# A change to a kernel

A Trainium2 kernel in raw Bass. Each change is traced through the code before it is run; then its result is given, and at the end why.

## The inputs

From the reference program:

~~~python
kernel_name = 'mk_xattn_ffn_d1_seqx_r2_7bd3d2'
~~~

The reference program's inputs, by name, type and shape:

~~~text
x: float32 [4, 1024, 1024]
ctx_2048: float32 [4, 1024, 1024]
mask_BxS2_ik0: int32 [4, 1024]
L0_xattn_Wq: float32 [1024, 1024]
L0_xattn_bq: float32 [1024]
L0_xattn_Wk: float32 [1024, 1024]
L0_xattn_bk: float32 [1024]
L0_xattn_Wv: float32 [1024, 1024]
L0_xattn_bv: float32 [1024]
L0_xattn_Wo: float32 [1024, 1024]
L0_xattn_bo: float32 [1024]
L0_xattn_ln_gamma: float32 [1024]
L0_xattn_ln_beta: float32 [1024]
L0_xattn_residual_scale: float32 []
L0_ffn_gate_weight: float32 [64, 1024]
L0_ffn_w_gate: float32 [64, 1024, 384]
L0_ffn_w_up: float32 [64, 1024, 384]
L0_ffn_w_down: float32 [64, 384, 1024]
~~~

## The kernel

This version passes the check below. Parts that the changes do not touch are left out, as marked.

~~~python
from contextlib import ExitStack
import math
import numpy as np
import concourse.bass as bass
from concourse import mybir
F32, F32R = mybir.dt.float32, mybir.dt.float32r
I32, U32 = mybir.dt.int32, mybir.dt.uint32
ALU, ACT, AX = mybir.AluOpType, mybir.ActivationFunctionType, mybir.AxisListType
P = 128
HD = 64
HALF = 512
TOPK = 8
# ... lines 13 to 27 left out
    def sem(self, name):
        self.sems.append(self.nc.alloc_semaphore(f"{self.name}_{name}"))
        return self.sems[-1]
# ... lines 31 to 41 left out
def projections_pass(nc, ctxT, x, wkT, wvT, wqT, bk, bv, bq, xnst, kst, vst, qst):
    H, T = ctxT.shape
    C = H // P
    NB = T // HALF
    NH = H // HD
# ... lines 47 to 49 left out
    HV = H // HALF
    K, V, Q = range(3)
    STORES = (4, 1, 4)
    with ExitStack() as st:
# ... lines 54 to 63 left out
        stats, mv = s.sb("stats", [P, 2, HV, 6]), s.sb("mv", [P, 2, 2])
        std, rstd, eps = s.sb("std", [P, 2, 1]), s.sb("rstd", [P, 2, 1]), s.sb("eps", [P, 1])
# ... lines 66 to 69 left out
        x_in, xn_stored = [s.sem(f"x_in{b}") for b in range(2)], [s.sem(f"xn_stored{b}") for b in range(2)]
# ... lines 71 to 81 left out
        def blocks(eng, body):
            for p in (K, V, Q):
                body(p, 0, 0)
                with eng.Fori(0, NB // 2 - 1) as i:
# ... lines 86 to 124 left out
        with nc.Block() as block:
# ... lines 126 to 161 left out
            def _(sp):
                for k in range(PIECES):
                    load_weights(sp, K, 0, k)
                def load_x(j, jb):
                    sp.dma_start(xin[:, jb], x[bass.ds(j * P, P), :]).then_inc(x_in[jb], 16)
# ... lines 167 to 186 left out
                def body(p, t2, b):
                    for g in range(ROUNDS):
                        store(p, t2, b, g)
                        if p == K and g % 2 == 0:
                            j, jb = norm_tile(t2, b, g), g // 2 % 2
                            sp.wait_ge(xn_done, j + 1)
                            sp.sem_inc(sp_passed, 1)
# ... lines 194 to 252 left out
            def _(dve):
# ... lines 254 to 267 left out
                def evacuate(p, t2, b, g):
                    n, q = number(p, t2, b) * ROUNDS + g, g % 2
                    if p == V:
                        dve.wait_ge(product_done, n + 1)
                        nc.vector.tensor_tensor(v32[:, q], acc[:, g % BANKS], bias_v[:, columns(g // LN)], ALU.add).then_inc(v32_done, 1)
# ... lines 273 to 277 left out
                    nc.vector.scalar_tensor_tensor(
                        out=o_lo[:, q], in0=acc[:, g % BANKS], scalar=(bias_k if p == K else bias_q)[:, g:g + 1], in1=f32(o_hi[:, q]),
                        op0=ALU.add, op1=ALU.subtract).then_inc(o_lo_done, 1)
                def layernorm(t2, b, g):
                    j, jb = norm_tile(t2, b, g), g // 2 % 2
                    dve.wait_ge(x_in[jb], 16 * (LN // 2 * (2 * t2 + b) + g // 4 + 1))
                    for h in range(HV):
                        nc.vector.bn_stats(stats[:, jb, h], xin[:, jb, columns(h)]).then_inc(stats_done, 1)
                    dve.wait_ge(stats_done, HV * (j + 1))
                    dve.sem_inc(dve_passed, 1)
                    nc.vector.bn_aggr(mv[:, jb], stats[:, jb]).then_inc(mv_done, 1)
                    dve.wait_ge(std_done, j + 1)
                    nc.vector.reciprocal(rstd[:, jb], std[:, jb]).then_inc(rstd_done, 1)
# ... lines 291 to 293 left out
                    nc.vector.tensor_scalar(by_quarter(xn[:, jb]), in_chunks(xin[:, jb]), mv[:, jb, 0:1], rstd[:, jb],
                                            ALU.subtract, ALU.mult).then_inc(xn_done, 1)
# ... lines 296 to 344 left out
def attention_pass(nc, kst, qst, vst, mask, ctxst, sums, rsums, B, S, woT, w_first, wo_hi, wo_lo, x, c_raw, r_t, x_t):
    NHB = kst.shape[0]
    NH, C, HV = NHB // B, S // P, S // HALF
    NPAIR = NHB // 2
    with ExitStack() as st:
# ... lines 350 to 356 left out
        H = NH * HD
# ... lines 358 to 380 left out
        with nc.Block() as block:
            @block.sync
            def _(sp):
# ... lines 384 to 416 left out
                for bt in range(B):
                    if bt:
                        load(0, bt, NH // 2 - 1, bt - 1)
                    with sp.Fori(1, NH // 2) as i:
# ... lines 421 to 424 left out
                for b in range(2):
                    sp.dma_start(x_t[:, b], x[b * P:(b + 1) * P, :]).then_inc(first_in, 16)
# ... lines 427 to 444 left out
            def pairs(eng, body):
                n = NH // 2
                body(0, 0, 0, True)
                for bt in range(B):
# ... lines 449 to 452 left out
                    elif n - 1 > first:
                        with eng.Fori(first, n - 1) as i:
# ... lines 455 to 457 left out
            def _(pe):
                def scores(pair, u):
# ... lines 460 to 465 left out
                    for h in range(HV):
# ... lines 467 to 470 left out
                def values(pair, u, first):
# ... lines 472 to 477 left out
                    for h in range(HV):
# ... lines 479 to 522 left out
            def _(dve):
# ... lines 524 to 538 left out
                    nc.vector.memset(f32(v[:, b, :, z:z + HD]), float(np.float32(1.0 + 1e-8)))
                    last = nc.vector.memset(f32(v[:, b, :, z + 2 * HD:z + 3 * HD]), 0.0)
                last.then_inc(const_ready, 1)
                dve.wait_ge(mask_in, 16)
                nc.vector.tensor_copy(m32[:], m_int[:]).then_inc(m_done, 1)
                dve.wait_ge(m_done, 1)
                nc.vector.tensor_scalar(m32[:], m32[:], 0.5, math.exp(CLIP), ALU.is_gt, ALU.mult).then_inc(m_done, 1)
                dve.wait_ge(m_done, 2)
                nc.vector.tensor_scalar(upper[:], m32[:], math.exp(-CLIP), None, ALU.max).then_inc(upper_ready, 1)
                dve.wait_ge(upper_ready, 1)
                clip(0, 0, 0)
                def weight_low(c, k):
                    dve.wait_ge(w_hi_done, c * WP + k + 1)
                    cols = slice(k * WCOL, (k + 1) * WCOL)
                    nc.vector.tensor_tensor(wo_lo[:, c, cols], w_raw[c][:, cols], f32(wo_hi[:, c, cols]), ALU.subtract).then_inc(w_lo_done, 1)
                def invert(bt):
                    dve.wait_ge(sums_in, 16 * (bt + 1))
                    if bt:
                        dve.wait_ge(inverses_stored, 16 * bt)
                    nc.vector.reciprocal(rsums_t[:], sums_t[:]).then_inc(inverted, 1)
                def body(pair, bt, next_bt, first, i=None):
                    for u in range(U):
                        n = pair * U + u
                        if u + 1 < U:
                            clip(n + 1, u + 1, bt)
                        elif next_bt is not None:
                            clip(n + 1, 0, next_bt)
                        low(n, u)
                        if u == 2 and not first:
                            context(pair - 1, 1)
                        if u == C + 2:
                            context(pair, 0)
                        if bt == SPLIT_AT and u % WP == 2:
                            weight_low(i, u // WP)
                        if bt and i == NH // 2 - 1 and u == 5:
                            invert(bt - 1)
                pairs(dve, body)
                context(NPAIR - 1, 1)
def directory(E):
    n_at, base_at, last_at, pairs_at, row_at = 0, E, 2 * E, 2 * E + 1, 2 * E + 2
    return n_at, base_at, last_at, pairs_at, row_at
def table_regions(E):
    return E + 4
def output_pass(nc, ctxst, sums, rsums, w_hi, w_lo, c_raw, r_t, x_t, bo, gamma, beta, rscale, x, gateT, acc, h2st, table, dir_sb, raw_first, w_first):
    H, T = ctxst.shape
    C, NT, E, HV = H // P, T // P, gateT.shape[1], H // HALF
    NCOL = 3
    n_at, base_at, last_at, pairs_at, row_at = directory(E)
    with ExitStack() as st:
        s = Scope(nc, st, "out")
        cn = s.sb("cn", [P, 2, C, P])
        sums_t, rsums_t = s.sb("sums_t", [P, P]), s.sb("rsums_t", [P, P])
        c_hi, c_lo = s.sb("c_hi", [P, 2, C, P], F32R), s.sb("c_lo", [P, 2, C, P], F32R)
        d, x1, h2 = s.sb("d", [P, 2, H]), s.sb("x1", [P, 2, H]), s.sb("h2", [P, 2, H])
        shift = s.sb("shift", [P, 1])
        scaled, h2T = s.sb("scaled", [P, H]), s.sb("h2T", [P, C, P])
        gamma_sb, beta_sb, gate_sb = s.sb("gamma", [P, H]), s.sb("beta", [P, H]), s.sb("gate", [P, C, E])
        bo_row = s.sb("bo_row", [1, H])
        bo_rows = s.sb("bo_rows", [P, H], F32R)
        HI_ROW, LO_ROW = slice(0, 1), slice(32, 33)
        rs_raw, rs_sb, eps = s.sb("rs_raw", [P, 1]), s.sb("rs", [P, 1]), s.sb("eps", [P, 1])
        ident, ones, before = s.sb("ident", [P, P]), s.sb("ones", [P, P]), s.sb("before", [P, P])
        ones_rows = s.sb("ones_rows", [P, P], F32R)
        stats, mv, std, rstd = s.sb("stats", [P, 2, HV, 6]), s.sb("mv", [P, 2, 2]), s.sb("std", [P, 2, 1]), s.sb("rstd", [P, 2, 1])
        logits, top, top_i, top_f, diff = s.sb("logits", [P, E]), s.sb("top", [P, TOPK]), s.sb("top_i", [P, TOPK], U32), s.sb("top_f", [P, TOPK]), s.sb("diff", [P, TOPK])
        e8, esum, rsum, iota_e, rowbase = s.sb("e8", [P, TOPK]), s.sb("esum", [P, 1]), s.sb("rsum", [P, 1]), s.sb("iota_e", [P, E]), s.sb("rowbase", [P, E])
        onehot, prod = s.sb("onehot", [P, 2, TOPK, E]), s.sb("prod", [P, TOPK, E])
        mask, seen = s.sb("mask", [P, 2, E]), s.sb("seen", [P, 2, E])
        token, slot_f, slot = s.sb("token", [P, 1]), s.sb("slot_f", [P, TOPK]), s.sb("slot", [P, 2, TOPK], I32)
        row_e, record = s.sb("row_e", [P, E]), s.sb("record", [P, 2, TOPK, 2])
        fill, zeros = s.sb("fill", [P, P, 2]), s.sb("zeros", [P, P])
        tile_id, cmp, started = s.sb("tile_id", [P, NCOL]), s.sb("cmp", [P, NCOL, E]), s.sb("started", [P, NCOL])
        first_of, row_f, row_i = s.sb("first_of", [P, NCOL]), s.sb("row_f", [P, NCOL]), s.sb("row_i", [P, NCOL], I32)
        cnt, tiles_i, tiles_f, upto, base, total_i, pairs_f, odd = s.sb("cnt", [P, E]), s.sb("tiles_i", [P, E], I32), s.sb("tiles_f", [P, E]), s.sb("upto", [P, E]), s.sb("base", [P, E]), s.sb("total_i", [P, 1], I32), s.sb("pairs_f", [P, 1]), s.sb("odd", [P, 1])
        o = s.ps("o", [P, 2, H])
        tps, lps, pps = s.ps("tps", [P, C, P]), s.ps("lps", [P, HALF]), s.ps("pps", [P, HALF])
        sums_in, inverted, inverses_stored = s.sem("sums_in"), s.sem("inverted"), s.sem("inverses_stored")
        c_in, x_in = [s.sem(f"c_in{i}") for i in range(2)], [s.sem(f"x_in{i}") for i in range(2)]
        consts_in, small_in, set_up, filled = s.sem("consts_in"), s.sem("small_in"), s.sem("set_up"), s.sem("filled")
        bo_zeroed, masks_ready, rs_ready, bo_ready, fill_ready = s.sem("bo_zeroed"), s.sem("masks_ready"), s.sem("rs_ready"), s.sem("bo_ready"), s.sem("fill_ready")
# ... lines 619 to 624 stand in the diff
        pool_passed, dve_passed = s.sem("pool_passed"), s.sem("dve_passed")
        seen_ready, seen_done = s.sem("seen_ready"), s.sem("seen_done")
        count_done, dir_step, dir_done, dir_stored = s.sem("count_done"), s.sem("dir_step"), s.sem("dir_done"), s.sem("dir_stored")
        raw_first_in = s.sem("raw_first_in")
        ctx_v = ctxst.rearrange("(c p) t -> p c t", p=P)
        last_batch = slice(NT - P // (H // HD), NT)
        REGIONS = table_regions(E)
        FILLS = REGIONS * REGION // (P * P)
        CONSTS = 2 + C
        def known(v):
            return isinstance(v, int)
        def tiles(eng, body):
            body(0, 0, 0, True, True, False, False, False)
            body(1, 1, 0, True, True, True, False, False)
            body(2, 0, 1, True, True, True, True, False)
            body(3, 1, 1, True, True, True, True, True)
            with eng.Fori(2, NT // 2 - 1) as h:
                body(2 * h, 0, h, True, True, True, True, True)
                body(2 * h + 1, 1, h, True, True, True, True, True)
            n = NT // 2
            body(NT - 2, 0, n - 1, True, True, True, True, True)
            body(NT - 1, 1, n - 1, True, False, True, True, True)
            body(NT, 0, n, False, False, True, True, True)
            body(NT + 1, 1, n, False, False, False, True, True)
            body(NT + 2, 0, n + 1, False, False, False, False, True)
        with nc.Block() as block:
            @block.sync
            def _(sp):
                def load_context(i, b):
                    sp.dma_start(c_raw[:, b], ctx_v[:, :, bass.ds(i * P, P)]).then_inc(c_in[b], 16)
                    for k in range(2):
                        src = rsums[bass.ds(i, 1)].rearrange("o (c k) n -> k c (o n)", k=2)[k].partition_broadcast(HD)
                        sp.dma_start(r_t[k * HD:(k + 1) * HD, b], src).then_inc(c_in[b], 16)
                def load_x(i, b):
                    sp.dma_start(x_t[:, b], x[bass.ds(i * P, P), :]).then_inc(x_in[b], 16)
                for b in range(2):
                    sp.sem_inc(c_in[b], 48)
                    sp.sem_inc(x_in[b], 16)
                sp.dma_start(sums_t[:], sums[last_batch].rearrange("k h n -> (k h) n")).then_inc(sums_in, 16)
                sp.wait_ge(cn_done, 1)
                load_context(2, 0)
                sp.wait_ge(inverted, 1)
                sp.dma_start(rsums[last_batch].rearrange("k h n -> (k h) n"), rsums_t[:]).then_inc(inverses_stored, 16)
                sp.wait_ge(inverses_stored, 16)
                def body(i, b, more_context, more):
                    if more_context:
                        sp.wait_ge(cn_done, i + 2)
                        load_context(i + 3, 1 - b)
                    sp.wait_ge(x1_done, i + 1)
                    if more:
                        load_x(i + 2, b)
                    sp.dma_start(acc[bass.ds(i * P, P), :], x1[:, b]).then_inc(stored[b], 16)
                    sp.wait_ge(h2_done, i + 1)
                    sp.dma_start(h2st[bass.ds(i * P, P), :], h2[:, b]).then_inc(stored[b], 16)
                for raw, src in zip(raw_first, w_first):
                    sp.dma_start(raw[:], src[0].rearrange("(c p) i -> p c i", p=P)).then_inc(raw_first_in, 16)
                with sp.Fori(0, NT // 2 - 2) as h:
                    body(2 * h, 0, True, True)
                    body(2 * h + 1, 1, True, True)
                body(NT - 4, 0, True, True)
                body(NT - 3, 1, False, True)
                body(NT - 2, 0, False, False)
                body(NT - 1, 1, False, False)
                for b in range(2):
                    sp.wait_ge(stored[b], 32 * (NT // 2))
                sp.wait_ge(raw_first_in, 32)
                sp.wait_ge(dir_done, 1)
                for k in range(NCOL):
                    at = row_at + 1 + k * P
                    sp.dma_start(dir_sb[0:1, at:at + P].rearrange("o (p q) -> o p q", q=1), row_i[:, k:k + 1]).then_inc(dir_stored, 16)
                sp.wait_ge(dir_stored, 16 * NCOL)
            @block.gpsimd
            def _(pool):
                nc.gpsimd.memset(f32(bo_rows[:]), 0.0).then_inc(bo_zeroed, 1)
                nc.gpsimd.memset(ident[:], 0.0).then_inc(set_up, 1)
                nc.gpsimd.memset(before[:], 1.0).then_inc(set_up, 1)
                nc.gpsimd.memset(ones[:], 1.0).then_inc(masks_ready, 1)
                nc.gpsimd.memset(f32(ones_rows[:]), 1.0).then_inc(masks_ready, 1)
                nc.gpsimd.memset(fill[:], 0.0).then_inc(set_up, 1)
                nc.gpsimd.memset(zeros[:], 0.0).then_inc(fill_ready, 1)
                pool.wait_ge(set_up, 3)
                nc.gpsimd.affine_select(out=ident[:], in_=ident[:], compare_op=ALU.not_equal, fill=1.0, base=0,
                                        pattern=[[-1, P]], channel_multiplier=1).then_inc(masks_ready, 1)
                nc.gpsimd.affine_select(out=before[:], in_=before[:], compare_op=ALU.is_gt, fill=0.0, base=0,
                                        pattern=[[1, P]], channel_multiplier=-1).then_inc(masks_ready, 1)
                nc.gpsimd.iota(iota_e[:], pattern=[[1, E]], base=0, channel_multiplier=0,
                               allow_small_or_imprecise_dtypes=True).then_inc(masks_ready, 1)
                nc.gpsimd.iota(token[:], pattern=[[0, 1]], base=0, channel_multiplier=1,
                               allow_small_or_imprecise_dtypes=True).then_inc(masks_ready, 1)
                nc.gpsimd.iota(tile_id[:], pattern=[[P, NCOL]], base=0, channel_multiplier=1,
                               allow_small_or_imprecise_dtypes=True).then_inc(masks_ready, 1)
                nc.gpsimd.iota(fill[:].bitcast(I32)[:, :, 0], pattern=[[1, P]], base=T, channel_multiplier=0).then_inc(fill_ready, 1)
                for dst, src in ((gamma_sb, row_broadcast(gamma, H)), (beta_sb, row_broadcast(beta, H))):
                    pool.dma_start(dst[:], src).then_inc(consts_in, 16)
                gate_rows = gateT.rearrange("(c s a) e -> c a s e", s=G, a=W)
                for c in range(C):
                    rows = slice(c % G * W, (c % G + 1) * W)
                    pool.dma_start(gate_sb[rows].rearrange("a (s h) e -> a h s e", s=G)[:, c // G], gate_rows[c]).then_inc(consts_in, 16)
                pool.wait_ge(fill_ready, 2)
                for k in range(FILLS):
                    rows = table[k * P * P:(k + 1) * P * P, :].rearrange("(p r) w -> p (r w)", p=P)
                    pool.dma_start(rows, fill[:].rearrange("p r w -> p (r w)")).then_inc(filled, 16)
                for dst in (acc, h2st):
                    for k in range(C):
                        pool.dma_start(dst[T:T + P, k * P:(k + 1) * P], zeros[:]).then_inc(filled, 16)
                pool.wait_ge(filled, 16 * (FILLS + 2 * C))
                def scatter(j, b):
                    pool.wait_ge(slot_done, j + 1)
                    pool.sem_inc(pool_passed, 1)
                    for k in range(TOPK):
# ... lines 735 to 743 stand in the diff
            def _(pe):
                def product(i, b, h):
                    if h == 0:
                        pe.wait_ge(c_lo_done, i + 1)
                        if not (known(i) and i < 2):
                            pe.wait_ge(d_done, i - 1)
                    first = known(i) and i == 0 and h == 0
                    cols = slice(h * HALF, (h + 1) * HALF)
                    for c in range(C):
                        nc.tensor.matmul(o[:, b, cols], c_hi[:, b, c], w_hi[:, c, cols], start=(c == 0), stop=False)
                        nc.tensor.matmul(o[:, b, cols], c_hi[:, b, c], w_lo[:, c, cols], start=False, stop=False)
                        nc.tensor.matmul(o[:, b, cols], c_lo[:, b, c], w_hi[:, c, cols], start=False, stop=False)
                    if first:
                        pe.wait_ge(bo_ready, 2)
                        pe.wait_ge(masks_ready, 7)
                    nc.tensor.matmul(o[:, b, cols], ones_rows[:], bo_rows[:, cols], start=False, stop=True).then_inc(gemm_done, 1)
                def transpose(j, b):
                    pe.wait_ge(h2_done, j + 1)
                    for c in range(C):
                        last = nc.tensor.transpose(tps[:, c], h2[:, b, c * P:(c + 1) * P], ident[:])
                    last.then_inc(t_done, 1)
                def logits_of(j):
                    if known(j) and j < 1:
                        pe.wait_ge(consts_in, 16 * CONSTS)
                    else:
                        pe.wait_ge(diff_done, j)
                    pe.wait_ge(h2T_done, j + 1)
                    for c in range(C):
                        last = nc.tensor.matmul(lps[:, 0:E], h2T[:, c], gate_sb[:, c], start=(c == 0), stop=(c == C - 1))
                    last.then_inc(logits_done, 1)
                def positions(j, b):
                    pe.wait_ge(mask_done, j + 1)
                    nc.tensor.matmul(pps[:, 0:E], before[:], mask[:, b], start=True, stop=False)
                    nc.tensor.matmul(pps[:, 0:E], ones[:], seen[:, b], start=False, stop=True).then_inc(pos_done, 1)
                def body(i, b, n, gemm, more, norm, router, slots):
                    if router:
                        transpose(i - 2, b)
                    if gemm:
                        product(i, b, 0)
                    if slots:
                        positions(i - 3, 1 - b)
                    if router:
                        logits_of(i - 2)
                    if gemm:
                        for h in range(1, HV):
                            product(i, b, h)
                tiles(pe, body)
                pe.wait_ge(slot_done, NT)
                nc.tensor.matmul(pps[:, 0:E], ones[:], seen[:, NT % 2], start=True, stop=True).then_inc(count_done, 1)
            @block.scalar
            def _(act):
                act.dma_start(bo_row[:], bo).then_inc(small_in, 16)
                act.dma_start(rs_raw[:], rscale.broadcast_to([P, 1])).then_inc(small_in, 16)
                act.wait_ge(cn_done, 1)
                nc.scalar.copy(c_hi[:, 0], cn[:, 0]).then_inc(c_hi_done, 1)
                act.wait_ge(small_in, 32)
                act.wait_ge(bo_zeroed, 1)
                nc.scalar.copy(bo_rows[HI_ROW], bo_row[:]).then_inc(bo_ready, 1)
                act.wait_ge(rs_ready, 2)
                def root(j, k):
                    act.wait_ge(mv_ready, 2 * j + k + 1)
                    nc.scalar.activation(std[:, k], mv[:, k, 1:2], ACT.Sqrt, bias=eps[:]).then_inc(std_ready, 1)
                def body(i, b, n, gemm, more, norm, router, slots):
                    if router:
                        act.wait_ge(t_done, i - 1)
                        nc.scalar.copy(h2T[:], tps[:]).then_inc(h2T_done, 1)
                    if norm:
                        root(i - 1, 0)
                    if more:
                        act.wait_ge(cn_done, i + 2)
                        if not (known(i) and i < 1):
                            act.wait_ge(gemm_done, HV * i)
                        nc.scalar.copy(c_hi[:, 1 - b], cn[:, 1 - b]).then_inc(c_hi_done, 1)
                    if norm:
                        root(i - 1, 1)
                        act.wait_ge(shift_done, i)
                        if not (known(i) and i < 3):
                            act.wait_ge(t_done, i - 2)
                        nc.scalar.activation(by_quarter(h2[:, 1 - b]), in_chunks(x1[:, 1 - b]), ACT.Identity, bias=shift[:],
                                             scale=rstd[:, 1]).then_inc(h2_done, 1)
                    if router:
                        act.wait_ge(diff_done, i - 1)
                        nc.scalar.activation(e8[:], diff[:], ACT.Exp, accum_out=esum[:]).then_inc(e8_done, 1)
                    if gemm:
                        act.wait_ge(gemm_done, HV * i + HV)
                        if not (known(i) and i < 2):
                            act.wait_ge(x1_done, i - 1)
                        nc.scalar.activation(d[:, b], o[:, b], ACT.Copy, scale=rs_sb[:]).then_inc(d_done, 1)
                tiles(act, body)
            @block.vector
            def _(dve):
                def divide(b, n):
                    dve.wait_ge(c_in[b], 48 * (n + 1))
                    nc.vector.tensor_tensor(cn[:, b], c_raw[:, b], r_t[:, b], ALU.mult).then_inc(cn_done, 1)
                def context_low(i, b):
                    dve.wait_ge(c_hi_done, i + 1)
# ... lines 840 to 846 stand in the diff
                    dve.wait_ge(norm_step, NORM_STEPS * i + at + HV)
                    carry_wait()
                    nc.vector.bn_aggr(mv[:, k], stats[:, k]).then_inc(mv_ready, 1)
                    meanwhile()
                    dve.wait_ge(std_ready, 2 * i + k + 1)
                    nc.vector.reciprocal(rstd[:, k], std[:, k]).then_inc(norm_step, 1)
                    dve.wait_ge(norm_step, NORM_STEPS * i + at + HV + 1)
                def normalize(i, b, nth, more):
                    dve.wait_ge(d_done, i + 1)
                    moments(i, 0, d[:, b], 0, (lambda: divide(b, nth)) if more else (lambda: None))
# ... lines 857 to 871 stand in the diff
                    nc.vector.tensor_tensor(row_e[:], pps[:, 0:E], rowbase[:], ALU.add).then_inc(slot_step, 1)
                def slot_products(j, b):
                    dve.wait_ge(slot_step, 3 * j + 1)
                    nc.vector.tensor_tensor(prod[:], onehot[:, b], row_e[:].unsqueeze(1).broadcast_to([P, TOPK, E]), ALU.mult).then_inc(slot_step, 1)
                def slot_sums(j, b):
                    dve.wait_ge(slot_step, 3 * j + 2)
                    nc.vector.tensor_reduce(slot_f[:], prod[:], AX.X, ALU.add).then_inc(slot_step, 1)
                def slot_numbers(j, b):
                    dve.wait_ge(slot_step, 3 * j + 3)
                    nc.vector.tensor_copy(slot[:, b], slot_f[:]).then_inc(slot_done, 1)
                ROUTE_STEPS = 6
                def route(j, b, done_before, before):
                    def step(k):
                        dve.wait_ge(route_step, ROUTE_STEPS * j + k)
                    dve.wait_ge(logits_done, j + 1)
                    nc.vector.tensor_copy(logits[:], lps[:, 0:E]).then_inc(route_step, 1)
                    if before:
                        slot_rows(*before)
                    step(1)
                    carry_wait()
                    nc.vector.max(top[:], logits[:]).then_inc(route_step, 1)
                    if before:
                        slot_products(*before)
                    step(2)
                    carry_wait()
                    nc.vector.max_index(top_i[:], top[:], logits[:]).then_inc(route_step, 1)
                    nc.vector.tensor_scalar(diff[:], top[:], top[:, 0:1], None, ALU.subtract).then_inc(diff_done, 1)
                    if before:
                        slot_sums(*before)
                    step(3)
                    nc.vector.tensor_copy(top_f[:], top_i[:]).then_inc(route_step, 1)
                    if before:
                        slot_numbers(*before)
                    step(4)
                    nc.vector.tensor_tensor(onehot[:, b], top_f[:].unsqueeze(2).broadcast_to([P, TOPK, E]),
                                            iota_e[:].unsqueeze(1).broadcast_to([P, TOPK, E]), ALU.is_equal).then_inc(route_step, 1)
                    step(5)
                    nc.vector.tensor_reduce(mask[:, b], onehot[:, b].rearrange("p k e -> p e k"), AX.X, ALU.add).then_inc(mask_done, 1)
                    dve.wait_ge(mask_done, j + 1)
                    if not (known(j) and j < 1):
                        dve.wait_ge(pos_done, j)
                    nc.vector.tensor_tensor(seen[:, 1 - b], seen[:, b], mask[:, b], ALU.add).then_inc(seen_done, 1)
                    dve.wait_ge(seen_done, j + 1)
                    dve.wait_ge(e8_done, j + 1)
                    nc.vector.reciprocal(rsum[:], esum[:]).then_inc(route_step, 1)
                    step(6)
                    dve.wait_ge(scattered[b], 16 * TOPK * done_before)
                    nc.vector.tensor_scalar(record[:, b, :, 1], e8[:], rsum[:], None, ALU.mult).then_inc(record_done, 1)
                    nc.vector.tensor_copy(record[:].bitcast(I32)[:, b, :, 0], token[:].broadcast_to([P, TOPK])).then_inc(record_done, 1)
                    dve.wait_ge(record_done, 3 * j + 2)
                    nc.vector.tensor_scalar(token[:], token[:], float(P), None, ALU.add).then_inc(record_done, 1)
                divide(0, 0)
                nc.vector.memset(eps[:], EPS).then_inc(rs_ready, 1)
                nc.vector.memset(seen[:, 0], 0.0).then_inc(seen_ready, 1)
                context_low(0, 0)
                dve.wait_ge(sums_in, 16)
                nc.vector.reciprocal(rsums_t[:], sums_t[:]).then_inc(inverted, 1)
                dve.wait_ge(small_in, 32)
                nc.vector.tensor_scalar(rs_sb[:], rs_raw[:], 0.0, RES_SCALE_MAX, ALU.max, ALU.min).then_inc(rs_ready, 1)
                dve.wait_ge(bo_ready, 1)
                nc.vector.tensor_tensor(bo_rows[LO_ROW], bo_row[:], f32(bo_rows[HI_ROW]), ALU.subtract).then_inc(bo_ready, 1)
                dve.wait_ge(masks_ready, 7)
                nc.vector.tensor_scalar(rowbase[:], iota_e[:], float(REGION), float(REGION), ALU.mult, ALU.add).then_inc(seen_ready, 1)
                dve.wait_ge(seen_ready, 2)
                dve.wait_ge(consts_in, 16 * CONSTS)
                def body(i, b, n, gemm, more, norm, router, slot):
                    if norm:
                        normalize(i - 1, 1 - b, n + b, more)
                    elif more:
                        divide(1 - b, n + b)
                        context_low(i + 1, 1 - b)
                    before = (i - 3, 1 - b) if slot else None
                    if router:
                        route(i - 2, b, n - 1, before)
                    elif slot:
                        for part in (slot_rows, slot_products, slot_sums, slot_numbers):
                            part(*before)
                tiles(dve, body)
                steps = [0]
                def step(instruction):
# ... lines 952 to 955 left out
                step(nc.vector.tensor_scalar(cnt[:], pps[:, 0:E], float(P - 1), None, ALU.add))
# ... lines 957 to 960 left out
                step(nc.vector.tensor_tensor_scan(upto[:], ones[:, 0:E], tiles_f[:], 0.0, ALU.mult, ALU.add))
                step(nc.vector.tensor_tensor(base[:], upto[:], tiles_f[:], ALU.subtract))
                last = slice(E - 1, E)
                step(nc.vector.tensor_scalar(pairs_f[:], upto[:, last], 1.0, None, ALU.add))
# ... lines 965 to 967 left out
                step(nc.vector.tensor_scalar(odd[:], pairs_f[:], 2.0, None, ALU.mult))
                step(nc.vector.tensor_tensor(odd[:], odd[:], upto[:, last], ALU.subtract))
                step(nc.vector.tensor_tensor(tiles_f[:, last], tiles_f[:, last], odd[:], ALU.add))
                step(nc.vector.tensor_tensor(upto[:, last], upto[:, last], odd[:], ALU.add))
                step(nc.vector.tensor_tensor(cmp[:], base[:].unsqueeze(1).broadcast_to([P, NCOL, E]),
                                             tile_id[:].unsqueeze(2).broadcast_to([P, NCOL, E]), ALU.is_le))
                step(nc.vector.tensor_reduce(started[:], cmp[:], AX.X, ALU.add))
                step(nc.vector.tensor_tensor(cmp[:], cmp[:], base[:].unsqueeze(1).broadcast_to([P, NCOL, E]), ALU.mult))
                step(nc.vector.tensor_reduce(first_of[:], cmp[:], AX.X, ALU.max))
                step(nc.vector.tensor_tensor(row_f[:], tile_id[:], first_of[:], ALU.subtract))
                step(nc.vector.tensor_scalar(row_f[:], row_f[:], float(P), None, ALU.mult))
                step(nc.vector.tensor_scalar(started[:], started[:], float(REGION), None, ALU.mult))
                step(nc.vector.tensor_tensor(row_f[:], row_f[:], started[:], ALU.add))
# ... lines 981 to 983 left out
                step(nc.vector.tensor_scalar(dir_sb[0:1, last_at:last_at + 1], upto[0:1, E - 1:E], -1.0, None, ALU.add))
                step(nc.vector.tensor_copy(dir_sb[0:1, pairs_at:pairs_at + 1], pairs_f[0:1, :]))
                nc.vector.memset(dir_sb[0:1, row_at:row_at + 1], 0).then_inc(dir_done, 1)
def experts_pass(nc, h2st, table, dir_sb, raw_first, w_gate, w_up, w_down, acc):
    E, H, I = w_gate.shape
    C, CI, HV = H // P, I // P, H // HALF
# ... lines 990 to 992 left out
    with ExitStack() as st:
# ... lines 994 to 1013 left out
        ready, zeroed, pool_passed, sp_passed = s.sem("ready"), s.sem("zeroed"), s.sem("pool_passed"), s.sem("sp_passed")
# ... lines 1015 to 1032 left out
        def experts(eng, body):
            with eng.Fori(0, E // 2 - 1) as h:
# ... lines 1035 to 1038 left out
        def expert_tiles(eng, e, first_tile, tile):
# ... lines 1040 to 1042 left out
            with eng.If(n > 1):
                with eng.Fori(1, n) as j:
                    tile(base + j)
        with nc.Block() as block:
            @block.sync
            def _(sp):
# ... lines 1049 to 1053 left out
                for loaded in raw_in[:2]:
                    sp.sem_inc(loaded, 16)
# ... lines 1056 to 1066 left out
                def tile(h, t, before):
                    sp.wait_ge(hidden_done, t + 2)
                    sp.sem_inc(sp_passed, 1)
# ... lines 1070 to 1072 left out
                    sp.sem_inc(y_free, 1)
                    record(rec_s[:, before], t - 1, rec_s_in[before])
                    sp.wait_ge(rows_done, t + 4)
                    sp.sem_inc(sp_passed, 1)
# ... lines 1077 to 1079 left out
                with sp.Fori(1, pairs) as h:
# ... lines 1081 to 1083 left out
                sp.sem_inc(y_free, 1)
                record(rec_s[:, 1], last_tile, rec_s_in[1])
                sp.wait_ge(rec_w_in, 16 * last_tile + 32)
                sp.sem_inc(sp_passed, 1)
                sp.wait_ge(rec_g_in, 16 * G * last_tile + 5 * 16 * G)
                sp.sem_inc(sp_passed, 1)
                sp.wait_ge(gathered, 16 * G * last_tile + 4 * 16 * G)
                sp.sem_inc(sp_passed, 1)
                sp.wait_ge(added[1], 16 * pairs + 16)
                sp.sem_inc(sp_passed, 1)
                sp.wait_ge(added[0], 16 * pairs)
                sp.sem_inc(sp_passed, 1)
            @block.gpsimd
            def _(pool):
# ... lines 1098 to 1103 left out
                def gather(t):
                    pool.wait_ge(turned_done, t)
                    pool.sem_inc(pool_passed, 1)
                    pool.wait_ge(rows_done, t + 1)
                    pool.sem_inc(pool_passed, 1)
# ... lines 1109 to 1112 left out
                def add(h, t, b):
                    pool.wait_ge(rec_s_in[b], 16 * (h + 1))
                    if b == 0 or not (isinstance(h, int) and h == 0):
                        pool.sem_inc(pool_passed, 1)
                        pool.wait_ge(added[1 - b], 16 * (h + 1 - b))
                    pool.sem_inc(pool_passed, 1)
                    pool.wait_ge(y_done, t + 3)
                    pool.sem_inc(pool_passed, 1)
                    nc.gpsimd.indirect_dma_start(
                        out=acc[:, :], out_offset=bass.IndirectOffsetOnAxis(ap=rec_s[:, b].bitcast(I32)[:, 0:1], axis=0),
                        in_=y[:, b], in_offset=None, compute_op=ALU.add).then_inc(added[b], 16)
# ... lines 1124 to 1128 left out
                def two_tiles(h):
                    gather(2 * h + 3)
                    add(h, 2 * h - 1, 1)
                    gather(2 * h + 4)
                    add(h, 2 * h, 0)
                two_tiles(0)
                with pool.Fori(1, pairs) as h:
                    two_tiles(h)
                add(pairs, last_tile, 1)
            @block.tensor
            def _(pe):
                pe.sem_inc(hT_done, 1)
                pe.wait_ge(ready, 1)
                def down(t, b):
                    pe.wait_ge(hT_lo_done, t + 2)
                    pe.wait_ge(y_done, t + 2)
                    for h in range(HV):
# ... lines 1146 to 1175 left out
                pe.sem_inc(gu_done, 1)
                down(last_tile, (E - 1) % 2)
            @block.scalar
            def _(act):
# ... lines 1180 to 1197 left out
                def load_down(e):
                    act.wait_ge(w_lo_done, PIECES * (e - 1) + PIECES)
                    act.sem_inc(act_passed, 1)
# ... lines 1201 to 1213 left out
                def first_tile(t, e, b, more):
# ... lines 1215 to 1223 left out
                    if more:
                        load_gate_up(e + 1, 0)
                        load_gate_up(e + 1, 1)
                act.sem_inc(y_done, 1)
# ... lines 1228 to 1243 left out
            def _(dve):
# ... lines 1245 to 1252 left out
                def token_rows(t):
# ... lines 1254 to 1256 left out
                    nc.vector.tensor_scalar(rows[:], rec_g[:].bitcast(I32)[:, :, 0], float(G), group[:], ALU.mult, ALU.add).then_inc(rows_done, 1)
# ... lines 1258 to 1262 left out
                def tile(t, e=None, b=None):
# ... lines 1264 to 1267 left out
                    nc.vector.scalar_tensor_tensor(out=hidden[:], in0=hidden[:], scalar=rec_w[:, 1:2], in1=up_ps[:, 0:I],
                                                   op0=ALU.mult, op1=ALU.mult).then_inc(hidden_done, 1)
# ... lines 1270 to 1280 left out
                dve.sem_inc(hidden_done, 1)
                dve.sem_inc(hT_lo_done, 1)
# ... lines 1283 to 1303 left out
def cross_attention_and_experts(nc, x, ctxT, mask, wqT, bq, wkT, bk, wvT, bv, woT, bo, gamma, beta, rscale,
                                gateT, w_gate, w_up, w_down, out):
    H, T = ctxT.shape
    B, E = mask.shape[1], w_gate.shape[0]
    S, NH = T // B, H // HD
# ... lines 1309 to 1314 left out
    I = w_gate.shape[2]
    projections_pass(nc, ctxT, x, wkT, wvT, wqT, bk, bv, bq, xnst, kst, vst, qst)
    with ExitStack() as first_st:
# ... lines 1318 to 1321 left out
        with ExitStack() as st:
            ahead = Scope(nc, st, "ahead")
            wo_hi, wo_lo = ahead.sb("wo_hi", [P, H // P, H], F32R), ahead.sb("wo_lo", [P, H // P, H], F32R)
            c_raw, r_t, x_t = ahead.sb("c_raw", [P, 2, H // P, P]), ahead.sb("r_t", [P, 2, H // P, P]), ahead.sb("x_t", [P, 2, H])
            wo_raw = raw[:].rearrange("p (c n) -> p c n", n=H)
            attention_pass(nc, kst, qst, vst, mask, ctxst, sums, rsums, B, S, woT, wo_raw, wo_hi, wo_lo, x, c_raw, r_t, x_t)
            output_pass(nc, ctxst, sums, rsums, wo_hi, wo_lo, c_raw, r_t, x_t, bo, gamma, beta, rscale, x, gateT, out, h2st, table, dir_sb, raw_first, (w_gate, w_up))
        experts_pass(nc, h2st, table, dir_sb, raw_first, w_gate, w_up, w_down, out)
def kernel(**inputs):
# ... lines 1331 to 1334 left out
    B, S, H = x.shape
    T = B * S
# ... lines 1337 to 1364 left out
~~~

## The check

Each version is built for the chip and then run in the instruction-level simulator with its race detector on. The run must end, and the outputs must be finite and agree with the reference within bounds. A version can fail by a data race, a semaphore race, a deadlock, NaN or inf, wrong values, a read of memory that it has not written, or a refusal by the build. The simulator fills memory that was never written with NaN and refuses most reads of bytes that still belong to an earlier tile.

## Change 1, to the kernel above

~~~diff
--- before.py
+++ after.py
@@ -619,6 +619,7 @@
         cn_done, c_hi_done, c_lo_done, gemm_done, d_done = s.sem("cn_done"), s.sem("c_hi_done"), s.sem("c_lo_done"), s.sem("gemm_done"), s.sem("d_done")
         norm_step, mv_ready, std_ready, x1_done, h2_done = s.sem("norm_step"), s.sem("mv_ready"), s.sem("std_ready"), s.sem("x1_done"), s.sem("h2_done")
         shift_done = s.sem("shift_done")
+        xb_done = s.sem("xb_done")
         t_done, h2T_done, logits_done, diff_done, e8_done = s.sem("t_done"), s.sem("h2T_done"), s.sem("logits_done"), s.sem("diff_done"), s.sem("e8_done")
         route_step, mask_done, record_done, pos_done, slot_step, slot_done = s.sem("route_step"), s.sem("mask_done"), s.sem("record_done"), s.sem("pos_done"), s.sem("slot_step"), s.sem("slot_done")
         stored, scattered = [s.sem(f"stored{i}") for i in range(2)], [s.sem(f"scattered{i}") for i in range(2)]
@@ -735,9 +736,22 @@
                         nc.gpsimd.indirect_dma_start(
                             out=table[:, :], out_offset=bass.IndirectOffsetOnAxis(ap=slot[:, b, k:k + 1], axis=0),
                             in_=record[:, b, k, :], in_offset=None).then_inc(scattered[b], 16)
-                with pool.Fori(0, NT // 2) as h:
+                def add_beta(i, b, nth):
+                    pool.wait_ge(x_in[b], 16 * nth)
+                    pool.sem_inc(pool_passed, 1)
+                    nc.gpsimd.tensor_tensor(x_t[:, b], x_t[:, b], beta_sb[:], ALU.add).then_inc(xb_done, 1)
+                pool.wait_ge(consts_in, 16 * CONSTS)
+                add_beta(0, 0, 1)
+                add_beta(1, 1, 1)
+                add_beta(2, 0, 2)
+                with pool.Fori(0, NT // 2 - 2) as h:
+                    add_beta(2 * h + 3, 1, h + 2)
                     scatter(2 * h, 0)
+                    add_beta(2 * h + 4, 0, h + 3)
                     scatter(2 * h + 1, 1)
+                add_beta(NT - 1, 1, NT // 2)
+                for j in range(NT - 4, NT):
+                    scatter(j, j % 2)
                 for b in range(2):
                     pool.wait_ge(scattered[b], 16 * TOPK * (NT // 2))
             @block.tensor
@@ -840,7 +854,7 @@
                     nc.vector.tensor_tensor(c_lo[:, b], cn[:, b], f32(c_hi[:, b]), ALU.subtract).then_inc(c_lo_done, 1)
                 def carry_wait():
                     dve.sem_inc(dve_passed, 1)
-                NORM_STEPS = 2 * (HV + 1) + 2
+                NORM_STEPS = 2 * (HV + 1) + 1
                 def moments(i, k, src, at, meanwhile):
                     for h in range(HV):
                         nc.vector.bn_stats(stats[:, k, h], src[:, h * HALF:(h + 1) * HALF]).then_inc(norm_step, 1)
@@ -857,15 +871,13 @@
                     nc.vector.scalar_tensor_tensor(out=scaled[:], in0=d[:, b], scalar=mv[:, 0, 0:1], in1=gamma_sb[:],
                                                    op0=ALU.subtract, op1=ALU.mult).then_inc(norm_step, 1)
                     dve.wait_ge(norm_step, NORM_STEPS * i + HV + 2)
-                    dve.wait_ge(x_in[b], 16 * nth)
-                    nc.vector.scalar_tensor_tensor(out=scaled[:], in0=scaled[:], scalar=rstd[:, 0], in1=x_t[:, b],
-                                                   op0=ALU.mult, op1=ALU.add).then_inc(norm_step, 1)
-                    dve.wait_ge(norm_step, NORM_STEPS * i + HV + 3)
+                    dve.wait_ge(xb_done, i + 1)
                     if not (known(i) and i < 2):
                         dve.wait_ge(stored[b], 32 * nth - 32)
-                    nc.vector.tensor_tensor(x1[:, b], scaled[:], beta_sb[:], ALU.add).then_inc(x1_done, 1)
+                    nc.vector.scalar_tensor_tensor(out=x1[:, b], in0=scaled[:], scalar=rstd[:, 0], in1=x_t[:, b],
+                                                   op0=ALU.mult, op1=ALU.add).then_inc(x1_done, 1)
                     dve.wait_ge(x1_done, i + 1)
-                    moments(i, 1, x1[:, b], HV + 3, (lambda: context_low(i + 2, b)) if more else (lambda: None))
+                    moments(i, 1, x1[:, b], HV + 2, (lambda: context_low(i + 2, b)) if more else (lambda: None))
                     nc.vector.tensor_scalar(shift[:], mv[:, 1, 0:1], rstd[:, 1], -1.0, ALU.mult, ALU.mult).then_inc(shift_done, 1)
                 def slot_rows(j, b):
                     dve.wait_ge(pos_done, j + 1)
~~~

### Trace

1. The diff, hunk by hunk.
- Hunk 1 allocates semaphore `xb_done`.
- Hunk 2 gives Pool `add_beta(i, b, nth)`, which adds `beta_sb` into `x_t[:, b]` in place. It waits on `consts_in` and `x_in[b]` and raises `xb_done`. The scatter loop shrinks to `Fori(0, NT // 2 - 2)`, with three adds before it and one add plus four scatters after it.
- Hunk 3 sets `NORM_STEPS` to `2 * (HV + 1) + 1`.
- Hunk 4 removes one DVE instruction, its `norm_step` increment and wait, and the DVE wait on `x_in[b]`. `x1[:, b]` is now written by a `scalar_tensor_tensor` after `xb_done` and `stored[b]`. The second `moments` starts at `HV + 2`.

2. Indices of `add_beta`. Tile i should use slot i % 2 and nth = i // 2 + 1. The prologue gives (0,0,1), (1,1,1), (2,0,2). Trip h=0 gives (3,1,2) and (4,0,3). A middle trip h=3 gives (9,1,5) and (10,0,6). The last trip, h = NT/2-3, gives (NT-3, 1, NT/2-1) and (NT-2, 0, NT/2). The epilogue gives (NT-1, 1, NT/2). Every tile appears once, in ascending order, so `xb_done` equals i+1 after tile i.

3. Indices of `scatter`. The loop covers 0 to NT-5 and the tail covers NT-4 to NT-1 with `j % 2`. NT is even by the pairing in `tiles`, so slots agree. The final `scattered[b]` target `16 * TOPK * (NT // 2)` still counts NT/2 scatters per slot.

4. Could `x_in[b]` be short or be met by the wrong load? `sp.sem_inc(x_in[b], 16)` gives 16 for tiles 0 and 1, already fetched by the attention pass under `first_in`. The wait on `first_in` is in lines left out, and the earlier DVE read relied on the same start. `load_x(i + 2, b)` adds 16: tile 2 makes 32 = 16*2 and tile 4 makes 48 = 16*3. Load 4 is issued only after `x1_done` >= 3, and x1(2) waits for `xb_done` >= 3, which follows Pool's wait for 32. One load per slot is therefore in flight, and no wait can be filled by a later DMA's partial increments.

5. Memory order on `x_t[:, b]`. The DMA writes it, Pool waits for the full `x_in` count and then reads and writes it, DVE waits `xb_done` >= i+1 and reads it, and SP waits `x1_done` >= i+1 before the next load. Does the `xb_done` increment mean that all cores have finished writing? The Trainium skill's page "GPSIMD Engine Reference" says a Pool instruction completes only when all eight cores are done, with writes landed in SBUF, and that waiting on its semaphore is the right guard. DVE does wait on it. The same page warns that consecutive Pool instructions do not order the cores against each other. Adds 0 and 1 use different slots and a later add on the same slot is separated by the whole chain above, so no Pool instruction reads another core's recent output.

6. Could add 1's increment satisfy `xb_done` >= 1 before add 0 lands? Both are on the Pool queue, and the skill's PSUM page calls the GpSimdE queue strict FIFO; each core handles its shares in order, so all eight shares of add 1 cannot be finished ahead of any share of add 0. The increment of 0 comes first.

7. `beta_sb` on Pool. Its DMA and those of `gamma_sb` and `gate_sb` total 2 + C transfers, and `CONSTS = 2 + C`, so `pool.wait_ge(consts_in, 16 * CONSTS)` waits for every one of them. DVE still waits on `consts_in` before reading `gamma_sb`.

8. Deadlock at the start. Pool reaches add 0 after `filled`, whose DMAs depend only on Pool's own memsets. Add 0 and add 1 need only 16. Add 2 needs load 2, hence x1(0), which needs `xb_done` >= 1. That has been given.

9. Deadlock in the loop. For scatter k, Pool's order is add k+3, then scatter k. Add k+3 needs x1(k+1), computed in DVE body k+2, with `xb_done` >= k+2 supplied by add k+1. The route calls before it reach route(k-1), which waits for scatter(k-3), already issued. SP must also have finished its body(k), needing h2(k); that rests on x1(k) and ACT's transposes of earlier tiles.
Scatter k needs slot(k), produced in body k+3 after normalize(k+2), which needs `xb_done` >= k+3 from add k+2. Within that body route(k+1) produces slot k before its own wait for scatter(k-1), which in any case precedes. With k=0: add 3 needs x1(1), and scatter 0 needs normalize(2), supplied by add 2.

10. Tail. Add NT-1 needs x1(NT-3), which is k = NT-4 of the same chain. After it no add stands between the scatters. Scatter NT-1 needs slot(NT-1) from body(NT+2), whose `before` is NT-1. SP's last `load_x` is in `body(NT - 3, 1, False, True)`, for tile NT-1, so the last `x_in[1]` value is 16*(NT/2), as awaited. The cycle does not form.

11. `norm_step` arithmetic. Take HV=2. The first `moments` gives 2 bn_stats and 1 reciprocal = 3, then `scaled` makes 4 = HV+2. The second `moments`, at=4, waits for 4+2=6 after its bn_stats and for 7 after its reciprocal. The new `NORM_STEPS` is 2*3+1 = 7. In general HV+1+1+HV+1 = 2HV+3, which equals the constant. Tile 1 starts from 7 exactly, and the same holds for register i.

12. Waits that went with the removed instruction. The `norm_step` >= HV+3 wait guarded the read of `scaled`; the new instruction reads the first `scaled` after the HV+2 wait that remains. The next tile's write of `scaled` comes after `dve.wait_ge(x1_done, i + 1)`, so the read is over.

13. Write of `x1[:, b]` over tile i-2. `stored[b]` >= 32*nth-32 still precedes it for i >= 2. It covers both the `acc` store, which reads x1, and the `h2st` store, issued after `h2_done`, so ACT's read of x1(i-2) is finished too.

14. Operands. Pool's fp32 `tensor_tensor` has three [P, H] SBUF operands, with no PSUM. On DVE, `scaled` and `x_t[:, b]` both start at partition 0, as does the scalar `rstd[:, 0]`, and only the output changed from `scaled` to `x1`. Three waits now stand before one DVE instruction; the setup already has `seen_ready`, `consts_in` and `c_in` in a row. SBUF is unchanged, and one semaphore is added to roughly fifty in this scope.

15. Values. x1 was (scaled*rstd + x) + beta and is now scaled*rstd + (x + beta). The difference is rounding in fp32. `TOPK` selection could flip only on a near tie at that level, and the same risk existed in the earlier order. Nothing else in the printed part of this pass reads `x_t`.

16. Weighing. No fault was found in indices, counts or order. The riskiest new access is Pool's in-place write of `x_t[:, b]` between a DMA and a DVE read; `pool.wait_ge(x_in[b], 16 * nth)` closes the front and `dve.wait_ge(xb_done, i + 1)` the back. The residual doubts are a router near-tie and unprinted code. The forecast is that the version should pass.

Verdict before the run: it passes the check (chance of passing: 90 in 100).

### Result

The version passed the check. It also gave the right result on a Trainium2 chip.

## Why change 1 passed

A near version deadlocked:

~~~text
DeadlockException: Deadlock detected!
simulate(): machine quiescent with 22 timeline(s) still parked — deadlock:
  Core 0: PL waits for DVE, DVE waits for PL.
  The program has branches, so an instruction said to be still to come may never run.
  Core 0: PL is stuck at I-13441 (EventSemaphore, just before kernel.py:736): out_slot_done (Sem138) is 0 and m
~~~

From that version to this one:

~~~diff
--- before.py
+++ after.py
@@ -744,11 +744,13 @@
                 add_beta(0, 0, 1)
                 add_beta(1, 1, 1)
-                with pool.Fori(0, NT // 2 - 1) as h:
+                add_beta(2, 0, 2)
+                with pool.Fori(0, NT // 2 - 2) as h:
+                    add_beta(2 * h + 3, 1, h + 2)
                     scatter(2 * h, 0)
-                    add_beta(2 * h + 2, 0, h + 2)
+                    add_beta(2 * h + 4, 0, h + 3)
                     scatter(2 * h + 1, 1)
-                    add_beta(2 * h + 3, 1, h + 2)
-                scatter(NT - 2, 0)
-                scatter(NT - 1, 1)
+                add_beta(NT - 1, 1, NT // 2)
+                for j in range(NT - 4, NT):
+                    scatter(j, j % 2)
                 for b in range(2):
                     pool.wait_ge(scattered[b], 16 * TOPK * (NT // 2))
~~~

The easiest place to break is Pool's single in-order stream, which now holds both `add_beta` and `scatter`. `scatter(0, 0)` waits for `slot_done` >= 1. DVE writes slot 0 in body 3, where `normalize(2, ...)` runs before `route` and its `slot_numbers`. That normalize waits at `dve.wait_ge(xb_done, i + 1)` for 3, so the add of tile 2 must stand before scatter 0 on Pool.

Here `add_beta(2, 0, 2)` stands before the loop, and in each trip `add_beta(2 * h + 3, 1, h + 2)` precedes `scatter(2 * h, 0)`. When scatter k is reached, adds up to k+3 are issued (in the tail, all of them up to NT-1), and slot k needs only add k+2, where that tile exists. Add k+3 itself needs `load_x` after x1(k+1), which add k+1 has already allowed.

In its first trip the near version had only adds 0 and 1 before `scatter(2 * h, 0)`, with add 2 behind it. Pool waited for slot 0 and DVE waited for `xb_done` 3. The message reports PL and DVE waiting for each other, with `out_slot_done` at 0; DVE's own wait is not printed and is likely the `xb_done` one. The rule comes from the code: an in-order engine must issue everything its awaited partner needs before it waits.

The trace in hindsight. Step 9 decided it: scatter k needs add k+2, and with k=0 `normalize(2)` is supplied by add 2, exactly the link missing in the near version. No step's conclusion is false, but three details are loose. Step 1 puts the `consts_in` wait in `add_beta`, while it stands once before the first call. Step 8 names only memsets before the `filled` DMAs, while an `iota` into `fill` also precedes them. Step 9 speaks of ACT's transposes, while `nc.tensor.transpose` runs on PE and ACT only waits for `t_done`. Recounted: `NORM_STEPS` is 7 for HV=2, `CONSTS` matches 2 + C transfers, and the last `x_in[1]` target is 16*(NT/2). Step 4 rested on the unprinted `first_in` wait for tiles 0 and 1. The pass settles the near-tie doubt of step 15 for the tested inputs only. The separate chip run also gave the right result.

To carry over. When new work is put on an engine queue that already waits for another engine, write out for the first trip which new item the awaited value depends on, and check that it is issued before that wait.
